# A change to a kernel

A Trainium2 kernel in raw Bass. Each change is traced through the code before it is run; then its result is given, and at the end why.

## The inputs

From the reference program:

~~~python
kernel_name = 'mk_macaron_d1_jaxref_r8_b293f8'
~~~

The reference program's inputs, by name, type and shape:

~~~text
L0_attn_x: float32 [2, 2048, 128]
L0_attn_rope_cos: float32 [508, 4]
L0_attn_rope_sin: float32 [508, 4]
L0_attn_wq: float32 [128, 128]
L0_attn_wk: float32 [128, 128]
L0_attn_wv: float32 [128, 128]
L0_attn_wo: float32 [128, 128]
L0_attn_q_norm_w: float32 [8]
L0_attn_k_norm_w: float32 [8]
L0_ffn_gate_w: float32 [8, 128]
L0_ffn_w_gate: float32 [8, 128, 176]
L0_ffn_w_up: float32 [8, 128, 176]
L0_ffn_w_down: float32 [8, 176, 128]
L0_ffn_sw_gate: float32 [128, 176]
L0_ffn_sw_up: float32 [128, 176]
L0_ffn_sw_down: float32 [176, 128]
L0_ffn_shared_gate_w: float32 [1, 128]
~~~

## The kernel

This version passes the check below. Parts that the changes do not touch are left out, as marked.

~~~python
from contextlib import ExitStack
import concourse.bass as bass
from concourse import mybir
F32 = mybir.dt.float32
F32R = mybir.dt.float32r
BF16 = mybir.dt.bfloat16
ALU = mybir.AluOpType
ACT = mybir.ActivationFunctionType
AX = mybir.AxisListType
P = 128
D = 128
BATCH, SEQ = 2, 2048
T = BATCH * SEQ
NT = T // P
BLK = 512
NB = T // BLK
TPB = BLK // P
BPS = SEQ // BLK
E = 8
I = 176
R = (E + 1) * I
CH = -(-R // P)
TAIL = R - (CH - 1) * P
TAIL_UP = P // 2
assert 0 < TAIL <= TAIL_UP and E * I <= (CH - 1) * P
HEADS, HD = 16, 8
HD1 = HD + 1
BH = BATCH * HEADS
PATCH = 508
KT = SEQ // P
LN_EPS, RMS_EPS = 1e-5, 1e-6
BUFS = 3
# ... lines 33 to 38 stand in the diff
MROW = KR
KS = KR + MR
HALF = P // 2
assert KS <= HALF
HI, LO = 0, 1
PASSES = [(HI, HI), (HI, LO), (LO, HI)]
def flat(a):
    return a[:] if len(a.shape) == 2 else a[:].rearrange("p c d -> p (c d)")
def prime(eng, *sems):
    for s in sems:
        eng.sem_inc(s, PRIME)
def build(nc, x_in, rope_cos, rope_sin, wq, wk, wv, wo, q_norm_w, k_norm_w, gate_w, w_gate, w_up,
# ... lines 51 to 54 left out
    q_rows = nc.dram_tensor("q_rows", (BH, HD, 3, SEQ), BF16).ap()
    k_rows = nc.dram_tensor("k_rows", (BH, HD, 3, SEQ), BF16).ap()
    sum_rows = nc.dram_tensor("sum_rows", (BH, HD1, SEQ), F32).ap()
    comb_rows = [nc.dram_tensor("comb_rows" + tag, (E + 1, T), F32).ap() for tag in ("1", "3")]
    nc.disable_value_cache = True
    with ExitStack() as ctx:
        def sb(name, shape, dt=F32):
            return ctx.enter_context(nc.sbuf_tensor(name, shape, dt))
        def sem(name):
            return ctx.enter_context(nc.semaphore(name))
        ps = ctx.enter_context(nc.psum_tensor("ps", [P, 8, BLK], F32))
        x = sb("x", [P, NT, D])
        stats = sb("stats", [P, NT, 6])
        xnT = [sb("xnT" + part, [P, T], F32R) for part in ("_hi", "_lo")]
        wgate = [sb("wgate" + part, [P, CH * P], F32R) for part in ("_hi", "_lo")]
        wup = [sb("wup" + part, [P, CH * P], F32R) for part in ("_hi", "_lo")]
        wdown = sb("wdown", [P, CH, D])
        ident = sb("ident", [P, P])
        identb = sb("identb", [P, P], BF16)
        block_rows = sb("block_rows", [P, NB, P])
        head_mean = sb("head_mean", [P, HEADS])
        swap = sb("swap", [P, P])
        rank = sb("rank", [P, E])
        gateT = [sb("gateT" + part, [P, P], F32R) for part in ("_hi", "_lo")]
        wqT = [sb("wqT" + part, [P, D], F32R) for part in ("_hi", "_lo")]
        wkT = [sb("wkT" + part, [P, D], F32R) for part in ("_hi", "_lo")]
        wvT = [sb("wvT" + part, [P, D], F32R) for part in ("_hi", "_lo")]
        woT = sb("woT", [P, D])
# ... lines 83 to 90 stand in the diff
        with ExitStack() as weights_ctx:
            raw_w = [weights_ctx.enter_context(nc.sbuf_tensor("raw_" + w, [P, CH * P], F32))
                     for w in ("wgate", "wup")] + [flat(wdown)]
            w_loaded = [sem("ld_" + w) for w in ("wgate", "wup", "wdown")]
            loaded = sem("ld_loaded")
            load_phase(nc, sem, sb, locals())
            norm_phase(nc, sem, "n1", ps, x, stats, xnT, ident, gateT, logits,
                       weights=list(zip(raw_w, (wgate, wup), w_loaded, W_DMAS)),
                       late=((loaded, 16 * 4), (w_loaded[2], 16 * W_DMAS[2])))
        comb_stored = sem("r1_comb_stored")
        routing_phase(nc, sem, "r1", ps, logits, rank, ident, combT, comb_rows[0], comb_stored)
        expert_phase(nc, sem, "e1", ps, x, xnT, wgate, wup, wdown, comb_rows[0], comb_stored, ident,
                     stats=stats)
        norm_phase(nc, sem, "n2", ps, x, stats, xnT, ident)
        qk_loaded = [sem(f"qk_loaded{i}") for i in range(BUFS)]
        qk_stored = [sem(f"qk_stored{i}") for i in range(2)]
        qkv_phase(nc, sem, ps, xnT, (wqT, wkT, wvT), norm_w, head_mean, swap, rope, ident, v,
                  q_rows, k_rows, q_head, k_head, qk_loaded, qk_stored)
        with ExitStack() as sums_ctx:
            def kept(name, shape, dt=F32):
                return sums_ctx.enter_context(nc.sbuf_tensor("at_" + name, shape, dt))
# ... lines 112 to 122 stand in the diff
        expert_phase(nc, sem, "e3", ps, x, xnT, wgate, wup, wdown, comb_rows[1], comb_stored, ident,
                     out_dram=out_dram)
def load_phase(nc, sem, sb, g):
    ps, ident, raw_w = g["ps"], g["ident"], g["raw_w"]
    x_loaded = [sem(f"ld_x_loaded{i}") for i in range(4)]
    consts = sem("ld_consts")
    filled = sem("ld_filled")
    turned = sem("ld_turned")
    copied = sem("ld_copied")
    lows = sem("ld_lows")
    with ExitStack() as tmp:
        def tb(name, shape, dt=F32):
            return tmp.enter_context(nc.sbuf_tensor(name, shape, dt))
        raw = tb("ld_raw", [P, 4, D])
        raw_gate = tb("ld_gate", [E + 1, D])
        raw_rope = tb("ld_rope", [P, 2, TPB, HD // 2])
# ... lines 139 to 142 left out
        first_turned = P - (PATCH - (TPB - 1) * P)
        block = tmp.enter_context(nc.Block())
        @block.sync
        def _(sp):
            sp.dma_start(ident[:], g["c_ident"]).then_inc(consts, 16)
            for i, w in enumerate(("wq", "wk", "wv", "wo")):
                sp.dma_start(raw[:, i, :], g[w]).then_inc(consts, 16)
            sp.dma_start(raw_gate[0:E, :], g["gate_w"]).then_inc(consts, 16)
            sp.dma_start(raw_gate[E:E + 1, :], g["shared_gate_w"]).then_inc(consts, 16)
# ... lines 152 to 156 left out
            for i, t in enumerate(("rope_cos", "rope_sin")):
                head = P - first_turned
                sp.dma_start(raw_rope[first_turned:P, i, 0, :], g[t][0:head, :]).then_inc(consts, 16)
                sp.dma_start(raw_rope[:, i, 1:TPB, :],
                             g[t][head:PATCH, :].rearrange("(n p) d -> p n d", p=P)).then_inc(consts, 16)
            w_loaded, loaded = g["w_loaded"], g["loaded"]
            for i, (routed, shared) in enumerate((("w_gate", "sw_gate"), ("w_up", "sw_up"))):
                sp.dma_start(raw_w[i][:, 0:E * I].rearrange("h (e i) -> h e i", e=E),
                               g[routed].rearrange("e h i -> h e i")).then_inc(w_loaded[i], 16)
                sp.dma_start(raw_w[i][:, E * I:R], g[shared]).then_inc(w_loaded[i], 16)
            tail_up = (CH - 1) * P + TAIL_UP
            sp.dma_start(raw_w[0][:, tail_up:tail_up + TAIL], g["sw_up"][:, I - TAIL:I]).then_inc(w_loaded[0], 16)
            full = E * I // P
            assert full * P == E * I and (CH - full - 1) * P < I <= (CH - full) * P
# ... lines 171 to 175 left out
            sp.dma_start(g["block_rows"][:], g["c_block_rows"]).then_inc(loaded, 16)
# ... lines 177 to 181 left out
        def _(pool):
# ... lines 183 to 185 left out
        def _(act):
# ... lines 187 to 191 left out
        def _(pe):
            pe.wait_ge(consts, 16 * 15)
            for i in range(4):
                pe.transpose(ps[:, i, 0:D], raw[:, i, :], ident[:]).then_inc(turned, 1)
            pe.transpose(ps[:, 4, 0:E + 1], raw_gate[:], ident[0:E + 1, 0:E + 1]).then_inc(turned, 1)
            pe.matmul(ps[:, 5, 0:2], dim_rows[:], raw_nw[:], start=True, stop=True).then_inc(turned, 1)
            for i in range(2):
                for n in range(TPB):
# ... lines 200 to 206 left out
        def _(dve):
# ... lines 208 to 211 left out
            for part in g["gateT"]:
                dve.memset(part[:].bitcast(F32), 0.0)
# ... lines 214 to 218 left out
            for n in range(NT):
                if n % (NT // 4) == 0:
                    dve.wait_ge(x_loaded[n // (NT // 4)], 16)
                dve.bn_stats(g["stats"][:, n, :], g["x"][:, n, :])
            dve.wait_ge(turned, 6)
            small = [(g[w], ps[:, i, 0:D]) for i, w in enumerate(("wqT", "wkT", "wvT"))]
            small.append((g["gateT"], ps[:, 4, 0:E + 1]))
            for parts, made in small:
                dve.tensor_copy(parts[HI][:, 0:made.shape[-1]], made).then_inc(copied, 1)
            dve.tensor_copy(g["woT"][:], ps[:, 3, 0:D]).then_inc(copied, 1)
            dve.tensor_scalar(g["norm_w"][:, 0:1], ps[:, 5, 0:1], float(HD) ** -0.5, None, ALU.mult).then_inc(copied, 1)
# ... lines 230 to 233 left out
            for parts, made in small:
                n = made.shape[-1]
                dve.tensor_tensor(parts[LO][:, 0:n], made, parts[HI][:, 0:n].bitcast(F32), ALU.subtract).then_inc(lows, 1)
# ... lines 237 to 241 left out
def norm_phase(nc, sem, tag, ps, x, stats, xnT, ident, gateT=None, logits=None,
# ... lines 243 to 253 left out
    kept = sem(tag + "_kept")
    TURNED, SCORED, BACK, BANKS = 0, 3, 5, 3
    NE = E + 1
    with ExitStack() as tmp:
        def tb(name, shape):
            return tmp.enter_context(nc.sbuf_tensor(f"{tag}_{name}", shape, F32))
# ... lines 260 to 264 left out
        spread = tb("spread", [P, NT])
# ... lines 266 to 268 left out
        xn = tb("xn", [P, 2, TPB, D])
        scoresT = tb("scoresT", [NE, 2, BLK])
        block = tmp.enter_context(nc.Block())
        @block.vector
        def _(dve):
            even, odd = stats[:, :, 0:3], stats[:, :, 3:6]
            dve.tensor_tensor(total[:], even[:, :, 1], odd[:, :, 1], ALU.add).then_inc(step, 1)
            dve.tensor_tensor(diff[:], even[:, :, 1], odd[:, :, 1], ALU.subtract).then_inc(step, 1)
            dve.tensor_tensor(within[:], even[:, :, 2], odd[:, :, 2], ALU.add).then_inc(step, 1)
            dve.wait_ge(step, 3)
            dve.scalar_tensor_tensor(between[:], diff[:], 0.25, diff[:], ALU.mult, ALU.mult).then_inc(step, 1)
            dve.tensor_scalar(spread[:], within[:], 1.0 / D, LN_EPS, ALU.mult, ALU.add).then_inc(step, 1)
            dve.tensor_scalar(mean[:], total[:], 0.5, None, ALU.mult).then_inc(step, 1)
            dve.wait_ge(step, 6)
            dve.tensor_tensor(var[:], between[:], spread[:], ALU.add).then_inc(step, 1)
            dve.wait_ge(rooted, 1)
            dve.reciprocal(rstd[:], std[:]).then_inc(step, 1)
            dve.wait_ge(step, 8)
            def low(b):
                dve.wait_ge(rounded, b + 1)
                cols = slice(b * BLK, (b + 1) * BLK)
                dve.tensor_tensor(xnT[LO][:, cols], ps[:, TURNED + b % BANKS, :], xnT[HI][:, cols].bitcast(F32),
                                  ALU.subtract).then_inc(rest, 1)
            for b in range(NB):
                if b >= 2:
                    dve.wait_ge(turned, b - 1)
                for j in range(TPB):
                    n = b * TPB + j
                    last = dve.tensor_scalar(xn[:, b % 2, j, :], x[:, n, :], mean[:, n:n + 1], rstd[:, n:n + 1],
                                             ALU.subtract, ALU.mult)
# ... lines 299 to 301 left out
            low(NB - 1)
        @block.tensor
        def _(pe):
# ... lines 305 to 312 left out
            def turn_back(b):
                pe.wait_ge(scored_kept, b + 1)
                if b >= 2:
                    pe.wait_ge(kept, b - 1)
                for j in range(TPB):
# ... lines 318 to 320 left out
            for b in range(NB + 4):
                if b < NB:
# ... lines 323 to 325 left out
                    for j in range(TPB):
                        last = pe.transpose(ps[:, TURNED + b % BANKS, j * P:(j + 1) * P], xn[:, b % 2, j, :], ident[:])
                    last.then_inc(turned, 1)
                if gateT is not None and 2 <= b < NB + 2:
# ... lines 330 to 333 left out
        def _(act):
            act.wait_ge(step, 7)
            act.activation(std[:], var[:], ACT.Sqrt).then_inc(rooted, 1)
            for b in range(NB + 4):
                if b < NB:
                    act.wait_ge(turned, b + 1)
                    act.activation(xnT[HI][:, b * BLK:(b + 1) * BLK], ps[:, TURNED + b % BANKS, :], ACT.Copy).then_inc(rounded, 1)
                if gateT is not None and 2 <= b < NB + 2:
# ... lines 342 to 346 left out
                if 1 <= b < 1 + len(weights):
                    raw, parts, arrived, dmas = weights[b - 1]
                    act.wait_ge(arrived, 16 * dmas)
                    act.activation(flat(parts[HI]), raw[:], ACT.Copy).then_inc(w_rounded, 1)
                if gateT is not None and b >= 4:
                    n = b - 4
                    act.wait_ge(back, n + 1)
                    act.activation(logits[:, n * TPB:(n + 1) * TPB, :],
                                   ps[:, BACK + n % 2, 0:TPB * NE].rearrange("p (n e) -> p n e", e=NE),
                                   ACT.Copy).then_inc(kept, 1)
        @block.gpsimd
# ... lines 358 to 364 stand in the diff
                for one in late:
                    sp.wait_ge(*one)
def routing_phase(nc, sem, tag, ps, logits, rank, ident, combT, comb_rows, comb_stored):
    step = sem(tag + "_step")
    shifted = sem(tag + "_shifted")
    exped = sem(tag + "_exped")
    split = sem(tag + "_split")
    turned = sem(tag + "_turned")
    kept = [sem(f"{tag}_kept{i}") for i in range(2)]
    NE = E + 1
    BANKS = 4
    with ExitStack() as tmp:
        def tb(name, shape, dt=F32):
            return tmp.enter_context(nc.sbuf_tensor(f"{tag}_{name}", shape, dt))
        ex = tb("ex", [P, NT, E])
        ex9 = tb("ex9", [P, NT, 1])
        prob = tb("prob", [P, NT, E])
        key = tb("key", [P, NT, E])
        first = tb("first", [P, NT, E])
        both = tb("both", [P, NT, E])
        rest = tb("rest", [P, NT, E])
        top = tb("top", [P, 6, NT])
        comb = tb("comb", [P, NT, NE])
        block = tmp.enter_context(nc.Block())
        def wide(a):
            return a.unsqueeze(2).broadcast_to([P, NT, E])
        @block.vector
        def _(dve):
# ... lines 393 to 397 left out
            lg = logits[:, :, 0:E]
            then(dve.tensor_reduce(top[:, 0, :], lg, AX.X, ALU.max))
            dve.tensor_tensor(ex[:], lg, wide(top[:, 0, :]), ALU.subtract).then_inc(shifted, 1)
            dve.wait_ge(exped, 2)
            then(dve.tensor_reduce(top[:, 1, :], ex[:], AX.X, ALU.add))
            then(dve.reciprocal(top[:, 2, :], top[:, 1, :]))
            then(dve.tensor_tensor(prob[:], ex[:], wide(top[:, 2, :]), ALU.mult))
            then(dve.tensor_reduce(top[:, 0, :], prob[:], AX.X, ALU.max))
            then(dve.tensor_tensor(key[:], prob[:], wide(top[:, 0, :]), ALU.is_equal))
            then(dve.tensor_tensor(key[:], key[:], rank[:].unsqueeze(1).broadcast_to([P, NT, E]), ALU.mult))
            then(dve.tensor_reduce(top[:, 3, :], key[:], AX.X, ALU.max))
            then(dve.tensor_tensor(first[:], key[:], wide(top[:, 3, :]), ALU.is_equal))
            then(dve.scalar_tensor_tensor(rest[:], first[:], -2.0, prob[:], ALU.mult, ALU.add))
            then(dve.tensor_reduce(top[:, 1, :], rest[:], AX.X, ALU.max))
            then(dve.tensor_tensor(key[:], rest[:], wide(top[:, 1, :]), ALU.is_equal))
            then(dve.tensor_tensor(key[:], key[:], rank[:].unsqueeze(1).broadcast_to([P, NT, E]), ALU.mult))
            then(dve.tensor_reduce(top[:, 3, :], key[:], AX.X, ALU.max))
            then(dve.tensor_tensor(both[:], key[:], wide(top[:, 3, :]), ALU.is_equal))
            then(dve.tensor_tensor(both[:], both[:], first[:], ALU.add))
            then(dve.tensor_tensor(top[:, 4, :], top[:, 0, :], top[:, 1, :], ALU.add))
            then(dve.reciprocal(top[:, 5, :], top[:, 4, :]))
            then(dve.tensor_tensor(both[:], both[:], prob[:], ALU.mult))
            then(dve.tensor_tensor(comb[:, :, 0:E], both[:], wide(top[:, 5, :]), ALU.mult))
            then(dve.tensor_scalar(ex9[:], ex9[:], 1.0, None, ALU.add))
            dve.reciprocal(comb[:, :, E:NE], ex9[:]).then_inc(split, 1)
            for b in range(1, NB, 2):
                dve.wait_ge(turned, b + 1)
                dve.tensor_copy(combT[:, b * BLK:(b + 1) * BLK],
                                ps[0:NE, b % BANKS, :]).then_inc(kept[1], 1)
        @block.scalar
        def _(act):
            act.activation(ex9[:], logits[:, :, E:NE], ACT.Exp, scale=-1.0).then_inc(exped, 1)
            act.wait_ge(shifted, 1)
            act.activation(ex[:], ex[:], ACT.Exp).then_inc(exped, 1)
            for b in range(0, NB, 2):
                act.wait_ge(turned, b + 1)
                act.activation(combT[:, b * BLK:(b + 1) * BLK],
                               ps[0:NE, b % BANKS, :], ACT.Copy).then_inc(kept[0], 1)
        @block.tensor
        def _(pe):
            pe.wait_ge(split, 1)
            for b in range(NB):
                if b >= BANKS:
                    pe.wait_ge(kept[b % 2], (b - BANKS) // 2 + 1)
                for j in range(TPB):
                    last = pe.transpose(ps[0:NE, b % BANKS, j * P:(j + 1) * P], comb[:, b * TPB + j, :], ident[:])
                last.then_inc(turned, 1)
        @block.sync
        def _(sp):
            for n in range(NB // 2):
                cols = slice(2 * n * BLK, 2 * (n + 1) * BLK)
                for i in range(2):
                    sp.wait_ge(kept[i], n + 1)
                sp.dma_start(comb_rows[:, cols], combT[:, cols]).then_inc(comb_stored, 16)
def expert_phase(nc, sem, tag, ps, x, xnT, wgate, wup, wdown, comb_rows, comb_stored, ident, stats=None,
# ... lines 453 to 461 left out
    added = sem(tag + "_added")
    stored = sem(tag + "_stored")
    rows = [P] * (CH - 1) + [TAIL]
    cw_loaded = [sem(f"{tag}_cw_loaded{c}") for c in range(CH)]
    pieces = []
    for c in range(CH):
        cuts = [0] + [r for r in range(1, rows[c]) if (c * P + r) % I == 0] + [rows[c]]
        pieces.append([(a, b, (c * P + a) // I) for a, b in zip(cuts, cuts[1:])])
    with ExitStack() as tmp:
        def tb(name, shape, dt=F32):
            return tmp.enter_context(nc.sbuf_tensor(f"{tag}_{name}", shape, dt))
        cw = tb("cw", [P, CH, BLK])
        silu = tb("silu", [P, 2, BLK])
        part = tb("part", [P, 2, BLK])
        hidden = tb("hidden", [P, 2, BLK])
        yT = tb("yT", [P, BLK])
        block = tmp.enter_context(nc.Block())
        GATE, UP, Y, YT = 0, 2, 6, 7
        def over_blocks(first, turn):
            first()
            for blk in range(NB):
                turn(blk, blk % 2, blk == NB - 1)
        @block.tensor
        def _(pe):
            def up(blk, par, c):
                n, i, cols = blk * CH + c, (par + c) % 2, slice(c * P, (c + 1) * P)
# ... lines 488 to 490 left out
                for bank, w, done in ((GATE, wgate, gated), (UP, wup, upped))[:1 if c == CH - 1 else 2]:
                    for m, (wp, xp) in enumerate(PASSES):
                        last = pe.matmul(ps[:, bank + i, :], w[wp][:, cols], xnT[xp][:, tokens],
                                         start=(m == 0), stop=(m == len(PASSES) - 1))
                    last.then_inc(done, 1)
            def down(blk, par, c):
# ... lines 497 to 499 left out
                pe.matmul(ps[:, Y, :], wdown[0:rows[c], c, :], hidden[0:rows[c], (par + c) % 2, :],
# ... lines 501 to 505 left out
            def turn(blk, par, last):
# ... lines 507 to 516 left out
                pe.wait_ge(added, blk + PRIME)
                for j in range(TPB):
# ... lines 519 to 522 left out
        def _(act):
            def gate(blk, par, c):
# ... lines 525 to 528 left out
                act.activation(silu[0:rows[c], i, :], ps[0:rows[c], GATE + i, :], ACT.Silu).then_inc(silued, 1)
# ... lines 530 to 543 left out
        def _(pool):
            def weigh(blk, par, c):
# ... lines 546 to 550 left out
                pool.tensor_tensor(part[0:rows[c], i, :], silu[0:rows[c], i, :], cw[0:rows[c], c, :],
                                   ALU.mult).then_inc(weighted, 1)
# ... lines 553 to 556 left out
            for it in range(1, NB // 2):
# ... lines 558 to 561 left out
        def _(dve):
            def multiply(blk, par, c):
# ... lines 564 to 571 left out
                dve.tensor_tensor(hidden[0:rows[c], i, :], part[0:rows[c], i, :], up, ALU.mult).then_inc(hidden_ready, 1)
            def first():
                for c in range(3 + TPB):
                    multiply(0, 0, c)
            def turn(blk, par, last):
                for c in range(3 + TPB, CH + 3):
# ... lines 578 to 582 left out
                tiles = x[:, bass.ds(blk * TPB, TPB), :].rearrange("p n d -> p (n d)")
                dve.scalar_tensor_tensor(tiles, ps[:, YT, :], 0.5, tiles, ALU.mult, ALU.add).then_inc(added, 1)
                for j in range(TPB):
                    if not last:
                        multiply(blk + 1, 1 - par, 3 + j)
                    if stats is not None:
                        dve.wait_ge(added, blk + 1 + PRIME)
                        dve.bn_stats(stats[:, bass.ds(blk * TPB + j, 1), :].rearrange("p n s -> p (n s)"),
                                     x[:, bass.ds(blk * TPB + j, 1), :].rearrange("p n d -> p (n d)"))
            prime(dve, added)
            over_blocks(first, turn)
        @block.sync
        def _(sp):
# ... lines 596 to 599 left out
            def turn(blk, last):
# ... lines 601 to 604 left out
                if out_dram is not None:
                    sp.wait_ge(added, blk + 1 + PRIME)
                    sp.dma_start(out_dram[:, bass.ds(blk * TPB, TPB), :],
                                 x[:, bass.ds(blk * TPB, TPB), :]).then_inc(stored, 16)
            sp.wait_ge(comb_stored, 16 * (NB // 2))
            for c in range(CH):
                load(0, c)
            for blk in range(0, NB - 1):
                turn(blk, False)
            turn(NB - 1, True)
            if out_dram is not None:
                sp.wait_ge(stored, 16 * NB)
def qkv_phase(nc, sem, ps, xnT, weights, norm_w, head_mean, swap, rope, ident, v, q_rows, k_rows,
              q_head, k_head, qk_loaded, stored):
    projected = sem("qk_projected")
# ... lines 620 to 625 left out
    inverted = sem("qk_inverted")
    widened = sem("qk_widened")
    spread = sem("qk_spread")
# ... lines 629 to 638 left out
    turned_blocks = [b * BPS + BPS - 1 for b in range(BATCH)]
    ORDER = turned_blocks + [n for n in range(NB) if n not in turned_blocks]
    FIRST_DONE = max(ORDER.index(n) for n in range(BPS))
    assert FIRST_DONE + BUFS <= NB
# ... lines 643 to 646 left out
    FACTORS = 2 * TPB * HEADS
    with ExitStack() as tmp:
        def tb(name, shape, dt=F32):
            return tmp.enter_context(nc.sbuf_tensor("qk_" + name, shape, dt))
# ... lines 651 to 653 left out
        inv = tb("inv", [P, FACTORS])
# ... lines 655 to 657 left out
        parts = tb("parts", [P, 2, 2, 3, BLK], BF16)
        block = tmp.enter_context(nc.Block())
        @block.tensor
        def _(pe):
            def project(m):
                cols = ORDER[m] * BLK
                for i in range(2):
                    if m >= 2:
                        pe.wait_ge(normed, 2 * (m - 2) + i + 1)
                    for n, (wp, xp) in enumerate(PASSES):
                        last = pe.matmul(ps[:, QK + 2 * (m % 2) + i, :], weights[i][wp][:], xnT[xp][:, cols:cols + BLK],
                                         start=(n == 0), stop=(n == len(PASSES) - 1))
                    last.then_inc(projected, 1)
            def project_v(m):
                if m >= 1:
                    pe.wait_ge(v_kept, m)
                for j in range(TPB):
                    tokens = slice(ORDER[m] * BLK + j * P, ORDER[m] * BLK + (j + 1) * P)
                    for n, (xp, wp) in enumerate(PASSES):
                        last = pe.matmul(ps[:, V, j * D:(j + 1) * D], xnT[xp][:, tokens], weights[2][wp][:],
                                         start=(n == 0), stop=(n == len(PASSES) - 1))
                last.then_inc(v_projected, 1)
            def mean(m):
                if m >= 1:
                    pe.wait_ge(rooted, m)
                for i in range(2):
                    pe.wait_ge(squared, 2 * m + i + 1)
                    for j in range(TPB):
                        at = (i * TPB + j) * HEADS
# ... lines 687 to 689 left out
            def spread_back(m, i):
# ... lines 691 to 695 left out
                for j in range(TPB):
                    last = pe.transpose(ps[:, BACK[i], j * P:(j + 1) * P], rstd[:, m % 2, i, j * P:(j + 1) * P], ident[:])
                last.then_inc(spread, 1)
# ... lines 699 to 707 left out
            for m in range(NB):
                mean(m)
                if m < NB - 1:
# ... lines 711 to 713 left out
                if m < NB - 1:
# ... lines 715 to 718 left out
        def _(act):
            def square(m, i):
                act.wait_ge(projected, 2 * m + i + 1)
                act.activation(sq[:, m % 2, i, :], ps[:, QK + 2 * (m % 2) + i, :], ACT.Square).then_inc(squared, 1)
            def keep_v(m):
                act.wait_ge(v_projected, m + 1)
                b, n = divmod(ORDER[m], BPS)
                act.activation(v[:, b, :, n * TPB:(n + 1) * TPB, :].rearrange("p h t d -> p t h d"),
                               ps[:, V, :].rearrange("p (t h d) -> p t h d", t=TPB, h=HEADS),
# ... lines 728 to 732 left out
            for m in range(NB):
                act.wait_ge(meaned, m + 1)
                if m >= 1:
                    act.wait_ge(inverted, m)
                act.activation(root[:], ps[:, MEAN, 0:FACTORS], ACT.Sqrt, bias=eps[:]).then_inc(rooted, 1)
                if m < NB - 1:
                    square(m + 1, 0)
                act.wait_ge(inverted, m + 1)
                for i in range(2):
                    act.activation(rstd[:, m % 2, i, :].rearrange("p (n d) -> p n d", d=HD),
                                   inv[:, i * TPB * HEADS:(i + 1) * TPB * HEADS].unsqueeze(2).broadcast_to([P, TPB * HEADS, HD]),
                                   ACT.Copy).then_inc(widened, 1)
                if m < NB - 1:
                    square(m + 1, 1)
                for i in range(2):
                    act.wait_ge(spread, 2 * m + i + 1)
                    act.activation(rstd[:, m % 2, i, :], ps[:, BACK[i], :], ACT.Copy).then_inc(spread_kept, 1)
                if m < NB - 1:
                    keep_v(m + 1)
                for i in range(2):
# ... lines 753 to 755 left out
                    act.activation(parts[:, m % 2, i, 0, :], qn[:, m % 2, i, :], ACT.Copy).then_inc(part0, 1)
        @block.vector
        def _(dve):
            def split(m):
                par = m % 2
                for i in range(2):
                    dve.wait_ge(part0, 2 * m + i + 1)
                    dve.tensor_tensor(left[:, par, i, :], qn[:, par, i, :], parts[:, par, i, 0, :],
                                      ALU.subtract).then_inc(rest1, 1)
                for i in range(2):
                    dve.wait_ge(rest1, 2 * m + i + 1)
                    dve.tensor_copy(parts[:, par, i, 1, :], left[:, par, i, :]).then_inc(part1, 1)
            dve.memset(eps[:], RMS_EPS).then_inc(eps_set, 1)
            for m in range(NB):
# ... lines 770 to 773 left out
                dve.reciprocal(inv[:], root[:]).then_inc(inverted, 1)
                if m >= 1:
                    split(m - 1)
                for i in range(2):
                    dve.wait_ge(spread_kept, 2 * m + i + 1)
                    dve.scalar_tensor_tensor(qn[:, par, i, :], ps[:, QK + 2 * par + i, :], norm_w[:, i:i + 1],
                                             rstd[:, par, i, :], ALU.mult, ALU.mult).then_inc(normed, 1)
                if m < len(turned_blocks):
                    for i in range(2):
                        dve.wait_ge(normed, 2 * m + i + 1)
                        dve.tensor_tensor(left[:, par, i, :], qn[:, par, i, :], rope[:, 0, :], ALU.mult).then_inc(cosed, 1)
                    for i in range(2):
                        dve.wait_ge(swapped, 2 * m + i + 1)
                        dve.tensor_tensor(rstd[:, par, i, :], ps[:, SWAP, :], rope[:, 1, :], ALU.mult).then_inc(sined, 1)
                    for i in range(2):
                        dve.wait_ge(cosed, 2 * m + i + 1)
                        dve.wait_ge(sined, 2 * m + i + 1)
                        dve.tensor_tensor(qn[:, par, i, :], left[:, par, i, :], rstd[:, par, i, :],
                                          ALU.add).then_inc(roped, 1)
            split(NB - 1)
        @block.gpsimd
        def _(pool):
            for m in range(NB):
                for i in range(2):
                    pool.wait_ge(part1, 2 * m + i + 1)
                    pool.tensor_tensor(parts[:, m % 2, i, 2, :], left[:, m % 2, i, :], parts[:, m % 2, i, 1, :],
                                       ALU.subtract).then_inc(part2, 1)
        @block.sync
        def _(sp):
            for m in range(NB):
                b, n = divmod(ORDER[m], BPS)
                for i, rows in enumerate((q_rows, k_rows)):
                    sp.wait_ge(part2, 2 * m + i + 1)
                    heads = rows[b * HEADS:(b + 1) * HEADS, :, :, n * BLK:(n + 1) * BLK]
                    sp.dma_start(heads.rearrange("h d j t -> (h d) j t"), parts[:, m % 2, i, :, :]).then_inc(stored[m % 2], 16)
                if m == FIRST_DONE:
# ... lines 810 to 816 stand in the diff
def load_head(sp, q, k, q_rows, k_rows, loaded):
    for base in (HALF, 0):
        for part in range(3):
            first = PAIRS.index((part, 0))
            times = 3 - part
            rows = slice(base + first * HD, base + (first + times) * HD)
            same = q_rows[:, part, :].unsqueeze(0).broadcast_to([times, HD, SEQ])
            sp.dma_start(q[rows, :], same).then_inc(loaded, 16)
            sp.dma_start(k[rows, :], k_rows[:, 0:times, :].rearrange("d j t -> j d t")).then_inc(loaded, 16)
SUM_DMAS = BPS
ROWS_OF_BATCH = HEADS * BPS
def load_sums(sp, b, sum_rows, o, den, loaded):
    heads = sum_rows[b * HEADS:(b + 1) * HEADS]
    sp.dma_start(den[b * ROWS_OF_BATCH:(b + 1) * ROWS_OF_BATCH, :],
                 heads[:, HD, :].rearrange("h (n t) -> h n t", n=BPS)).then_inc(loaded, 16)
# ... lines 832 to 848 stand in the diff
    max_found = sem("at_max_found")
    max_split = sem("at_max_split")
    max_zeroed = sem("at_max_zeroed")
    max_placed = sem("at_max_placed")
    scored = sem("at_scored")
    exped = sem("at_exped")
    weighed = sem("at_weighed")
    values_placed = sem("at_values_placed")
    sums_kept = sem("at_sums_kept")
    def turned_at(h):
        return 0 if isinstance(h, int) and h == 0 else 1 + (h - 1) * ENTRIES + 4 * (TURN_MAXIMA + 1)
    def entry(h, g, c, last=False):
        return 1 + h * ENTRIES + g * CHUNKS + c + (1 if g > TURN_MAXIMA and not last else 0)
    def bank(i, g, c, last=False):
        return (1 + i * ENTRIES + g * CHUNKS + c + (1 if g > TURN_MAXIMA and not last else 0)) % SRING
    def turned_bank(i):
        return (1 + (i - 1) * ENTRIES + 4 * (TURN_MAXIMA + 1)) % SRING
    with ExitStack() as tmp:
        mx = [kept(f"mx{i}", [P, KT, 2]) for i in range(BUFS)]
        neg = [kept(f"neg{i}", [P, KT]) for i in range(BUFS)]
        res = kept("res", [P, KT])
        zero = kept("zero", [P, KT])
        mparts = [kept(f"mparts{i}", [P, MR, KT], BF16) for i in range(BUFS)]
        mrows = kept("mrows", [MR * KT, P], BF16)
        sums = kept("sums", [P, BLK])
        o = kept("o", [P, BPS, BLK])
        den = kept("den", [P, BLK])
        inv = kept("inv", [P, BLK])
        prob = tmp.enter_context(nc.sbuf_tensor("at_prob", [P, PROBS, CHUNKS, BLK], F32))
        block = tmp.enter_context(nc.Block())
        S, M, O = 0, SRING, SRING + 2 * MRING
        @block.gpsimd
        def _(pool):
# ... lines 882 to 884 left out
            def split(h, i):
# ... lines 886 to 889 left out
                pool.tensor_tensor(mparts[i][:, 0, :], neg[i][:], zero[:], ALU.add).then_inc(max_split, 1)
                pool.wait_ge(max_split, at + 1)
                pool.tensor_tensor(res[:], neg[i][:], mparts[i][:, 0, :], ALU.subtract).then_inc(max_split, 1)
                pool.wait_ge(max_split, at + 2)
                pool.tensor_tensor(mparts[i][:, 1, :], res[:], zero[:], ALU.add).then_inc(max_split, 1)
                pool.wait_ge(max_split, at + 3)
                pool.tensor_tensor(mparts[i][:, 2, :], res[:], mparts[i][:, 1, :], ALU.subtract).then_inc(max_split, 1)
            def replace(h, i):
                pool.wait_ge(weighed, (h + 1) * KT + PRIME)
# ... lines 899 to 916 left out
        def _(sp):
            def place_maxima(h, i):
                sp.wait_ge(exped, turned_at(h) + 1)
                sp.dma_start(q[i][MROW:MROW + MR, :], mrows[:]).then_inc(max_placed, 16)
            def store_sums(h):
                sp.wait_ge(sums_kept, h + 1 + PRIME)
                for c in range(CHUNKS):
                    cols = slice(c * BLK, (c + 1) * BLK)
                    sp.dma_start(sum_rows[h][:, cols], sums[32 * c:32 * c + HD1, :]).then_inc(sums_stored, 16)
            def turn(h, i):
                place_maxima(h + 1, (i + 1) % BUFS)
                sp.wait_ge(weighed, (h + 1) * KT + PRIME)
# ... lines 929 to 934 stand in the diff
            for it in range(0, BH // BUFS - 1):
                for i in range(BUFS):
                    turn(it * BUFS + i, i)
            for h in range((BH // BUFS - 1) * BUFS, BH):
                if h < BH - BUFS:
                    turn(h, h % BUFS)
                else:
                    if h < BH - 1:
                        place_maxima(h + 1, (h + 1) % BUFS)
                    store_sums(h)
                if h == BH - 2:
                    load_sums(sp, 0, sum_rows, o, den, o_loaded[0])
        @block.scalar
        def _(act):
            def exps(h, i, g, last=False):
                for c in range(CHUNKS):
                    act.wait_ge(scored, entry(h, g, c, last) + 1)
                    act.activation(prob[:, g % PROBS, c, :], ps[:, S + bank(i, g, c, last), :], ACT.Exp).then_inc(exped, 1)
            def keep_sums(h):
                act.wait_ge(weighed, (h + 1) * KT + PRIME)
                act.wait_ge(sums_stored, 16 * SUM_DMAS * h + PRIME)
                act.activation(sums[:], ps[:, O, :], ACT.Copy).then_inc(sums_kept, 1)
            def keep_maxima(h, bank_at):
# ... lines 958 to 960 left out
                act.activation(mrows[:], ps[0:MR * KT, S + bank_at, 0:P], ACT.Copy).then_inc(exped, 1)
            def turn(h, i, last=False):
                for g in range(1, KT):
                    if not (isinstance(h, int) and h == 0 and g < PROBS):
                        act.wait_ge(weighed, h * KT + max(g - PROBS, -1) + 1 + PRIME)
                    exps(h, i, g, last)
                    if g == TURN_MAXIMA and not last:
                        keep_maxima(h + 1, turned_bank(i + 1))
                if not last:
                    act.wait_ge(weighed, (h + 1) * KT - PROBS + 1 + PRIME)
# ... lines 971 to 981 left out
        def _(pe):
            def maxima(h, i, j):
# ... lines 984 to 986 left out
                at = M + 2 * (j // 2 % MRING) + j % 2
# ... lines 988 to 994 left out
            def turn_maxima(h, i, bank_at):
                free(turned_at(h))
                pe.wait_ge(max_split, (h + 1) * VSTEPS)
                pe.matmul(ps[0:MR * KT, S + bank_at, 0:P], mparts[i][:].rearrange("p a t -> p (a t)"), identb[:],
                          start=True, stop=True).then_inc(scored, 1)
            def scores(h, i, g, c, last=False):
                free(entry(h, g, c, last))
                pe.matmul(ps[:, S + bank(i, g, c, last), :], k[i][0:KS, g * P:(g + 1) * P],
                          q[i][0:KS, c * BLK:(c + 1) * BLK], start=True, stop=True).then_inc(scored, 1)
            def weigh(h, i, g, last=False):
# ... lines 1005 to 1008 left out
                for c in range(CHUNKS):
                    last = pe.matmul(ps[32 * c:32 * c + 32, O, :], vals[i][:, g, :], prob[:, g % PROBS, c, :],
                                     start=(g == 0), stop=(g == KT - 1), skip_group_check=True)
                last.then_inc(weighed, 1)
            def turn(h, i, loads=None, last=False):
                nxt, far = (i + 1) % BUFS, (i + AHEAD) % BUFS
                for g in range(1, KT + 1):
                    if g == LAG + 1 and loads is not None:
                        pe.wait_ge(qk_loaded[far], 16 * LOAD_DMAS * loads)
                    if g == KT and not last:
                        pe.wait_ge(max_placed, 16 * (h + 2))
                    for c in range(CHUNKS):
                        if g < KT:
                            scores(h, i, g, c, last)
                        elif not last:
                            pe_next(h, nxt, c, i)
                        if g <= LAG and not last:
                            maxima(h + 1, nxt, (KT - LAG + g - 1) * CHUNKS + c)
                        elif g > LAG and loads is not None:
                            maxima(h + AHEAD, far, (g - LAG - 1) * CHUNKS + c)
# ... lines 1029 to 1034 stand in the diff
                          q[nxt][0:KS, c * BLK:(c + 1) * BLK], start=True, stop=True).then_inc(scored, 1)
            prime(pe, weighed)
            for h in range(AHEAD):
                pe.wait_ge(qk_loaded[h], 16 * LOAD_DMAS)
                for j in range(STEPS if h == 0 else (KT - LAG) * CHUNKS):
                    maxima(h, h, j)
                    if h == 1 and j == 3 * CHUNKS:
                        turn_maxima(0, 0, 0)
            pe.wait_ge(max_placed, 16)
            for c in range(CHUNKS):
                scores(0, 0, 0, c)
            for it in range(0, TURNS // BUFS):
                for i in range(BUFS):
                    turn(it * BUFS + i, i, loads=it + 1 + (i + AHEAD) // BUFS)
# ... lines 1049 to 1051 left out
        def _(dve):
            def reduce(h, i, j):
                dve.wait_ge(max_scored, h * PAIRS_OF_HEAD + j + 1)
                at = M + 2 * (j % MRING)
# ... lines 1056 to 1063 left out
                dve.wait_ge(max_reduced, (h + 1) * PAIRS_OF_HEAD)
                if not (isinstance(h, int) and h < BUFS):
                    dve.wait_ge(max_split, (h - BUFS + 1) * VSTEPS)
                dve.tensor_reduce(neg[i][:], mx[i][:], AX.X, ALU.max, negate=True).then_inc(max_found, 1)
            for j in range(2):
                reduce(0, 0, j)
            for h in range(BUFS):
                turn(h, h)
            for it in range(1, TURNS // BUFS):
                for i in range(BUFS):
                    turn(it * BUFS + i, i)
            for h in range(TURNS, BH):
# ... lines 1076 to 1138 stand in the diff
        "L0_ffn_shared_gate_w"]
def _constants():
    import numpy as np
    row = np.arange(P)
    col = np.arange(CH * P)
    expert = np.tile(np.arange(E + 1), 3)
    return {
        "ident": np.eye(P, dtype=np.float32),
        "expert_rows": (expert[:, None] == col[None, :] // I).astype(np.float32),
        "block_rows": np.stack([row[:, None] == (b * HEADS + row[None, :] // HD) * BPS + n
                                for b in range(BATCH) for n in range(BPS)], axis=1).astype(np.float32),
        "dim_rows": (np.arange(HD)[:, None] == row[None, :] % HD).astype(np.float32),
# ... lines 1151 to 1156 left out
        "rank": np.tile(np.arange(E, 0, -1, dtype=np.float32), (P, 1)),
    }
def kernel(**inputs):
# ... lines 1160 to 1172 left out
    args.append(nc.dram_tensor("out_0_dram", (BATCH, SEQ, D), F32, kind="ExternalOutput").ap())
# ... lines 1174 to 1176 left out
~~~

## The check

Each version is built for the chip and then run in the instruction-level simulator with its race detector on. The run must end, and the outputs must be finite and agree with the reference within bounds. A version can fail by a data race, a semaphore race, a deadlock, NaN or inf, wrong values, a read of memory that it has not written, or a refusal by the build. The simulator fills memory that was never written with NaN and refuses most reads of bytes that still belong to an earlier tile. The race detector takes semaphore waits and drains, with what follows from them, as order. Queue order serves between TensorE's matmuls and transposes, except in the row-tile case below; on another engine it does not order a compute instruction's write after an earlier compute instruction's read, whatever the distance. It also counts as data races, when nothing orders them, two engines on one PSUM bank and 32-partition quadrant, reads included; two matmuls from different row tiles of one tiling mode into one bank and quadrant; and two Pool instructions in which different Q7 cores both read or both write the same 16 partitions, the cores being counted from each operand's start partition. A wait on an engine's compute instruction covers its earlier compute instructions. Most reads of SBUF or PSUM bytes last written under another tensor's name are refused, padding included.

## Change 1, to the kernel above

~~~diff
--- before.py
+++ after.py
@@ -33,6 +33,7 @@
 PROBS = 4
 W_DMAS = (3, 2, 3)
 PRIME = 1
+W_PIECE = 208
 PAIRS = [(0, 0), (0, 1), (0, 2), (1, 0), (1, 1), (2, 0)]
 KR = len(PAIRS) * HD
 MR = 3
@@ -83,8 +84,8 @@
         norm_w = sb("norm_w", [P, 2])
         rope = sb("rope", [P, 2, BLK])
         logits = sb("logits", [P, NT, E + 1])
-        combT = sb("combT", [E + 1, T])
         v = sb("v", [P, BATCH, HEADS, KT, HD])
+        combT = v[0:E + 1].rearrange("p b h t d -> p (b h t d)")
         q_head = [sb(f"q_head{i}", [P, SEQ], BF16) for i in range(BUFS)]
         k_head = [sb(f"k_head{i}", [P, SEQ], BF16) for i in range(BUFS)]
         vals = [sb(f"vals{i}", [P, KT, 32]) for i in range(BUFS)]
@@ -112,11 +113,13 @@
             sums_stored = sem("sums_stored")
             o_loaded = [sem(f"o_loaded{b}") for b in range(BATCH)]
             inverted = sem("inverted")
+            oT = kept("oT", [P, 2, BLK])
+            done = [sem("op_" + name) for name in ("spread", "divided", "projected", "added")]
             o, den, inv = attention_phase(nc, sem, kept, ps, v, identb, q_head, k_head, vals, q_rows,
                                           k_rows, qk_loaded, qk_stored, sum_rows, sums_stored,
-                                          o_loaded, inverted)
-            output_phase(nc, sem, ps, x, stats, woT, block_rows, sum_rows, sums_stored, o, den, inv,
-                         o_loaded, inverted)
+                                          o_loaded, inverted, x, stats, woT, block_rows, oT, done)
+            output_phase(nc, ps, x, stats, woT, block_rows, sum_rows, sums_stored, o, den, inv,
+                         o_loaded, inverted, oT, done)
         norm_phase(nc, sem, "n3", ps, x, stats, xnT, ident, gateT, logits)
         comb_stored = sem("r3_comb_stored")
         routing_phase(nc, sem, "r3", ps, logits, rank, ident, combT, comb_rows[1], comb_stored)
@@ -358,7 +361,10 @@
         def _(pool):
             for i, (raw, parts, _, _) in enumerate(weights):
                 pool.wait_ge(w_rounded, i + 1)
-                pool.tensor_tensor(flat(parts[LO]), raw[:], flat(parts[HI]).bitcast(F32), ALU.subtract)
+                for c in range(0, CH * P, W_PIECE):
+                    cols = slice(c, c + W_PIECE)
+                    pool.tensor_tensor(flat(parts[LO])[:, cols], raw[:, cols], flat(parts[HI])[:, cols].bitcast(F32),
+                                       ALU.subtract)
         if late is not None:
             @block.sync
             def _(sp):
@@ -810,7 +816,7 @@
                     for i in range(2):
                         sp.wait_ge(stored[i], 16 * 2 * len(range(i, m + 1, 2)))
                 h = m - FIRST_DONE
-                if 0 <= h < BUFS:
+                if h == 0:
                     load_head(sp, q_head[h], k_head[h], q_rows[h], k_rows[h], qk_loaded[h])
 LOAD_DMAS = 12
 assert PAIRS == [(a, b) for a in range(3) for b in range(3 - a)]
@@ -832,17 +838,18 @@
     for n in range(BPS):
         sp.dma_start(o[:, n, :], heads[:, 0:HD, n * BLK:(n + 1) * BLK]).then_inc(loaded, 16)
 def attention_phase(nc, sem, kept, ps, v, identb, q, k, vals, q_rows, k_rows, qk_loaded, qk_stored,
-                    sum_rows, sums_stored, o_loaded, inverted):
+                    sum_rows, sums_stored, o_loaded, inverted, x, stats, woT, block_rows, oT, done):
     CHUNKS = SEQ // BLK
     STEPS = KT * CHUNKS
     PAIRS_OF_HEAD = STEPS // 2
     ENTRIES = STEPS + 1
-    AHEAD, LAG = 2, 9
+    AHEAD, LAG = 2, 11
     TURNS = BH - AHEAD
     SRING = 3
     MRING = 2
     VSTEPS = 4
-    TURN_MAXIMA = LAG + 3
+    TURN_MAXIMA = LAG + 2
+    OUT_FROM = KT - 2 * BPS
     assert TURNS % BUFS == 0 and BUFS * ENTRIES % SRING == 0 and PAIRS_OF_HEAD % MRING == 0
     max_scored = sem("at_max_scored")
     max_reduced = sem("at_max_reduced")
@@ -929,6 +936,8 @@
                 load_head(sp, q[i], k[i], q_rows[h + BUFS], k_rows[h + BUFS], qk_loaded[i])
                 store_sums(h)
             prime(sp, sums_stored)
+            for h in range(1, BUFS):
+                load_head(sp, q[h], k[h], q_rows[h], k_rows[h], qk_loaded[h])
             for i in range(2):
                 sp.wait_ge(qk_stored[i], 16 * NB)
             place_maxima(0, 0)
@@ -1029,6 +1038,12 @@
                     if g == TURN_MAXIMA and not last:
                         turn_maxima(h + 1, nxt, turned_bank(i + 1))
                     weigh(h, i, g - 1, last)
+                    if last and g >= OUT_FROM:
+                        blk, part = divmod(g - OUT_FROM, 2)
+                        if part == 0:
+                            output_spread(pe, blk, ps, M, block_rows, inv, inverted, done)
+                        else:
+                            output_project(pe, blk, ps, M, oT, woT, done)
             def pe_next(h, nxt, c, i):
                 free(entry(h + 1, 0, c))
                 pe.matmul(ps[:, S + bank(i + 1, 0, c), :], k[nxt][0:KS, 0:P],
@@ -1076,63 +1091,70 @@
                 turn(h, h % BUFS, last=(h == BH - 1))
             dve.wait_ge(o_loaded[0], 16 * (1 + BPS))
             dve.reciprocal(inv[0:ROWS_OF_BATCH, :], den[0:ROWS_OF_BATCH, :]).then_inc(inverted, 1)
+            for blk in range(BPS + 1):
+                if blk < BPS:
+                    output_divide(dve, blk, ps, M, o, oT, done)
+                if blk >= 1:
+                    output_add(dve, blk - 1, ps, M, x, stats, done)
     return o, den, inv
-def output_phase(nc, sem, ps, x, stats, woT, block_rows, sum_rows, sums_stored, o, den, inv, o_loaded,
-                 inverted):
-    spread = sem("op_spread")
-    divided = sem("op_divided")
-    projected = sem("op_projected")
-    added = sem("op_added")
-    SPREAD, OUT = 0, 2
+def rows_of(blk):
+    b = blk // BPS
+    return slice(b * ROWS_OF_BATCH, (b + 1) * ROWS_OF_BATCH)
+def output_spread(pe, blk, ps, bank, block_rows, inv, inverted, done):
+    spread, divided, _, _ = done
+    pe.wait_ge(inverted, blk // BPS + 1)
+    if blk >= 2:
+        pe.wait_ge(divided, blk - 1)
+    pe.matmul(ps[:, bank + blk % 2, :], block_rows[rows_of(blk), blk, :], inv[rows_of(blk), :],
+              start=True, stop=True).then_inc(spread, 1)
+def output_project(pe, blk, ps, bank, oT, woT, done):
+    _, divided, projected, added = done
+    pe.wait_ge(divided, blk + 1)
+    if blk >= 2:
+        pe.wait_ge(added, blk - 1)
+    for j in range(TPB):
+        last = pe.matmul(ps[:, bank + 2 + blk % 2, j * D:(j + 1) * D], oT[:, blk % 2, j * P:(j + 1) * P], woT[:],
+                         start=True, stop=True)
+    last.then_inc(projected, 1)
+def output_divide(dve, blk, ps, bank, o, oT, done):
+    spread, divided, projected, _ = done
+    dve.wait_ge(spread, blk + 1)
+    if blk >= 2:
+        dve.wait_ge(projected, blk - 1)
+    dve.tensor_tensor(oT[:, blk % 2, :], o[:, blk % BPS, :], ps[:, bank + blk % 2, :], ALU.mult).then_inc(divided, 1)
+def output_add(dve, blk, ps, bank, x, stats, done):
+    _, _, projected, added = done
+    dve.wait_ge(projected, blk + 1)
+    tiles = x[:, blk * TPB:(blk + 1) * TPB, :].rearrange("p n d -> p (n d)")
+    dve.tensor_tensor(tiles, ps[:, bank + 2 + blk % 2, :], tiles, ALU.add).then_inc(added, 1)
+    dve.wait_ge(added, blk + 1)
+    for j in range(blk * TPB, (blk + 1) * TPB):
+        dve.bn_stats(stats[:, j, :], x[:, j, :])
+def output_phase(nc, ps, x, stats, woT, block_rows, sum_rows, sums_stored, o, den, inv, o_loaded,
+                 inverted, oT, done):
     with ExitStack() as tmp:
-        oT = tmp.enter_context(nc.sbuf_tensor("op_oT", [P, 2, BLK], F32))
         o_second = tmp.enter_context(nc.sbuf_tensor("op_o_second", [P, BPS, BLK], F32))
         block = tmp.enter_context(nc.Block())
-        def rows(blk):
-            b = blk // BPS
-            return slice(b * ROWS_OF_BATCH, (b + 1) * ROWS_OF_BATCH)
         @block.sync
         def _(sp):
             sp.wait_ge(sums_stored, 16 * SUM_DMAS * BH + PRIME)
             load_sums(sp, 1, sum_rows, o_second, den, o_loaded[1])
         @block.vector
         def _(dve):
-            for blk in range(NB + 1):
-                if blk == BPS:
-                    dve.wait_ge(o_loaded[1], 16 * (1 + BPS))
-                    dve.reciprocal(inv[rows(blk), :], den[rows(blk), :]).then_inc(inverted, 1)
+            dve.wait_ge(o_loaded[1], 16 * (1 + BPS))
+            dve.reciprocal(inv[rows_of(BPS), :], den[rows_of(BPS), :]).then_inc(inverted, 1)
+            for blk in range(BPS, NB + 1):
                 if blk < NB:
-                    dve.wait_ge(spread, blk + 1)
-                    if blk >= 2:
-                        dve.wait_ge(projected, blk - 1)
-                    sums = (o, o_second)[blk // BPS][:, blk % BPS, :]
-                    dve.tensor_tensor(oT[:, blk % 2, :], sums, ps[:, SPREAD + blk % 2, :], ALU.mult).then_inc(divided, 1)
-                if blk >= 1:
-                    n = blk - 1
-                    dve.wait_ge(projected, n + 1)
-                    tiles = x[:, n * TPB:(n + 1) * TPB, :].rearrange("p n d -> p (n d)")
-                    dve.tensor_tensor(tiles, ps[:, OUT + n % 2, :], tiles, ALU.add).then_inc(added, 1)
-                    dve.wait_ge(added, n + 1)
-                    for j in range(n * TPB, (n + 1) * TPB):
-                        dve.bn_stats(stats[:, j, :], x[:, j, :])
+                    output_divide(dve, blk, ps, 0, o_second, oT, done)
+                if blk > BPS:
+                    output_add(dve, blk - 1, ps, 0, x, stats, done)
         @block.tensor
         def _(pe):
-            for blk in range(NB + 1):
+            for blk in range(BPS, NB + 1):
                 if blk < NB:
-                    pe.wait_ge(inverted, blk // BPS + 1)
-                    if blk >= 2:
-                        pe.wait_ge(divided, blk - 1)
-                    pe.matmul(ps[:, SPREAD + blk % 2, :], block_rows[rows(blk), blk, :], inv[rows(blk), :],
-                              start=True, stop=True).then_inc(spread, 1)
-                if blk >= 1:
-                    n = blk - 1
-                    pe.wait_ge(divided, n + 1)
-                    if n >= 2:
-                        pe.wait_ge(added, n - 1)
-                    for j in range(TPB):
-                        last = pe.matmul(ps[:, OUT + n % 2, j * D:(j + 1) * D], oT[:, n % 2, j * P:(j + 1) * P], woT[:],
-                                         start=True, stop=True)
-                    last.then_inc(projected, 1)
+                    output_spread(pe, blk, ps, 0, block_rows, inv, inverted, done)
+                if blk > BPS:
+                    output_project(pe, blk - 1, ps, 0, oT, woT, done)
 _INS = ["L0_attn_x", "L0_attn_rope_cos", "L0_attn_rope_sin", "L0_attn_wq", "L0_attn_wk", "L0_attn_wv",
         "L0_attn_wo", "L0_attn_q_norm_w", "L0_attn_k_norm_w", "L0_ffn_gate_w", "L0_ffn_w_gate",
         "L0_ffn_w_up", "L0_ffn_w_down", "L0_ffn_sw_gate", "L0_ffn_sw_up", "L0_ffn_sw_down",
~~~

### Trace

1. Hunks in order.
 - `W_PIECE = 208` is a new constant.
 - `combT` is no longer a tensor of its own; it is a view of `v[0:E + 1]`.
 - `oT` moves into `sums_ctx`, and the four `done` semaphores are now made beside it, before `attention_phase`. Both phases receive them.
 - In `norm_phase`, the Pool subtraction of the weights is cut into column pieces.
 - `qkv_phase` loads only head 0. Heads 1 and 2 load at the start of attention's sync stream.
 - `LAG` goes from 9 to 11, `TURN_MAXIMA` from 12 to 13, and `OUT_FROM = KT - 2 * BPS` is new.
 - In the last turn PE also issues `output_spread`/`output_project` on banks M..M+3 (3 to 6). DVE issues `output_divide`/`output_add` for blocks 0 to 3.
 - `output_phase` keeps blocks 4 to 7 on banks 0 to 3.

2. `combT` as a view. `v` holds 2·16·16·8 = 4096 elements per partition, which equals T, so `combT[:, b * BLK:(b + 1) * BLK]` keeps its indices. Does anything still need `v` when it is overwritten? In r1 `v` has no values yet. The DMA that reads `combT` is covered by `sp.wait_ge(comb_stored, 16 * (NB // 2))` in e1, before qkv's `keep_v` writes. In r3 attention has finished with `v`. The tensor name is the same for write and read. This closes.

3. Space. `combT` gives back 16 KiB per partition. `oT` (4 KiB) now lives through attention, where it did not before. The net there is a reduction, and in the output phase `oT` merely has another owner.

4. Pool pieces. CH·P = 13·128 = 1664 = 8·208, so there is no ragged piece. Columns are disjoint and every operand starts at partition 0, so each Q7 core keeps its own 16 partitions. `pool.wait_ge(w_rounded, i + 1)` precedes all eight. This closes.

5. Head loads. ORDER is [3, 7, 0, 1, 2, 4, 5, 6], so FIRST_DONE = 4. At m = 4 SP waits for `stored[0]` at 96 and `stored[1]` at 64, all the increments issued so far on each, so batch 0's rows have landed. The loads of heads 1 and 2 follow later on the same SP stream and read batch 0 rows only; the stores possibly still in flight are those of blocks 5 and 6, in batch 1. PE waits `qk_loaded[1]` at 192 in its prologue, and for head 2 `16 * LOAD_DMAS * loads` with loads = 0 + 1 + 2 // 3 = 1. This closes.

6. LAG and TURN_MAXIMA. For g = 1, `maxima` of h+1 takes step (16 − 11)·4 = 20; for g = 11 it ends at 63. For g = 12 to 16, head h+2 takes steps 0 to 19. The prologue gives head 1 (16 − 11)·4 = 20 steps, and `j == 3 * CHUNKS` = 12 is still reached. `turned_at(h + 1)` = 1 + 65h + 56, exactly after g = 13's four chunks (entries 1 + 65h + 0..55); g = 14 starts one later through `g > TURN_MAXIMA`. The ring stays consistent.

7. Can the turn of the maxima block? At g = 13 PE has issued pairs 0 to 3 of h+2 before `turn_maxima`. Pairs 2 and 3 need pairs 0 and 1 reduced. The body of DVE's turn is partly left out, but the opening `for j in range(2): reduce(0, 0, j)` suggests that two pairs run ahead of the `neg` reduction. Pairs 0 and 1 are then read without needing anything later from PE. No cycle is visible there.

8. Bank use of the output code in the last turn. With SRING = 3, M = 3 and O = 7, so `output_spread` writes 3 and 4 and `output_project` writes 5 and 6. The last turn issues no maxima (`g <= LAG and not last`, and no loads). DVE's last reads of banks 3 to 6 come before its `reciprocal(...).then_inc(inverted, 1)`, and `pe.wait_ge(inverted, 1)` covers them. Scores stay in banks 0 to 2. No collision is found.

9. Can `inverted` reach 1 while PE stands at g = 8 of turn 31? SP's h = 30 step needs `sums_kept` 32, the prime included, hence `weighed` for heads 0 to 30, all before turn 31. Then `load_sums(sp, 0, ...)` raises `o_loaded[0]` to 80 and DVE inverts. Nothing in that chain needs PE past g = 8.

10. First trips of the output in turn 31, OUT_FROM = 16 − 8 = 8. g = 8: blk 0, spread. g = 9: blk 0, project, waits `divided` 1; DVE divides block 0 after `spread` 1. g = 10: spread 1. g = 11: project 1, waits `divided` 2. g = 12: spread 2, waits `divided` 1. g = 13: project 2, waits `divided` 3 and `added` 1. DVE's order divide 0, divide 1, add 0, divide 2 meets these. g = 14: spread 3. g = 15: project 3, waits `divided` 4 and `added` 2. DVE runs divide 3 after add 1, so it proceeds. All four blocks are finished at g = 15.

11. Last trip. The loop is `for g in range(1, KT + 1)`, so g = 16 also runs: it must, since `weigh(h, i, g - 1, last)` does group 15 there. After that weigh, the guard `if last and g >= OUT_FROM` is true with no upper bound. `divmod(16 - 8, 2)` = (4, 0), so `output_spread(pe, 4, ...)` is issued. The values 8 to 16 are nine, one more than 2·BPS = 8.

12. What does that call wait for? `pe.wait_ge(inverted, blk // BPS + 1)` with blk = 4 is `inverted >= 2`. In attention DVE increments `inverted` once, for batch 0's rows. Its loop `for blk in range(BPS + 1)` issues no further reciprocal. The second increment is `dve.reciprocal(inv[rows_of(BPS), :], ...)` in `output_phase`, in another `nc.Block()`.

13. Can DVE get into that block while PE is stuck? The kernel uses the end of a block as the join of its engines: for example n3's DVE and r3's `exped` activation read data of the former phase without a semaphore of that phase among the printed lines. On that reading PE never leaves attention's block, DVE never starts the second reciprocal, and the wait is never met. If the engines were not joined, block 4's spread would still be issued twice: `spread` would reach 5 from the copy in bank 3, and `output_divide(dve, 4, ps, 0, ...)` could read bank 0 before or during its own matmul. So the kernel is not saved either way.

14. Does anything fail sooner? `rows_of(4)` is 64:128 for both `block_rows` and `inv`, so the extra matmul is a legal instruction and the build has no shape reason to object. `output_project`'s operands are full 128-partition fp32, as before. `output_add` waits for `added` before `bn_stats`, and `oT[:, blk % 2]` is protected by `projected >= blk - 1`. No race is met before turn 31's end.

15. Weighing. The alias, the head loads, the new lag and the bank reuse all close. The certain fault is the ninth trip of the inserted PE code: at g = 16 of head 31 PE waits for `inverted` to reach 2, which only the following block supplies. It is met on every schedule, after all attention work. The forecast is a hang.

Verdict before the run: it deadlocks (chance of passing: 4 in 100).

### Result

The version deadlocked.

~~~text
DeadlockException: Deadlock detected!
simulate(): machine quiescent with 5 timeline(s) still parked — deadlock:
  Core 0: PL waits for ACT, ACT waits for PL.
  Core 0: PL is stuck at I-22020 (EventSemaphore, just after kernel.py:903): barrier_Pool_Activation_PE_DVE_SP_gather (Sem96) is 3 and must be >= 4. ACT I-22116 (Drain, just before kernel.py:339) would add 1, but comes 1 instruction after I-22012, where ACT is stuck; 16 more instructions would add to it.
  Core 0: ACT is stuck at I-22012 (EventSemaphore, just after kernel.py:965): barrier_Pool_Activation_PE_DVE_SP_release (Sem97) is 0 and must be >= 1. PL I-22021 (EventSemaphore) would add 4, but comes 1 instruction after I-22020, where PL is stuck; 4 more instructions would add to it.
  Core 0: SP is stuck at I-22018 (EventSemaphore, just before kernel.py:836): barrier_Pool_Activation_PE_DVE_SP_release (Sem97) is 0 and must be >= 1. PL I-22021 (EventSemaphore) would add 4, but comes 1 instruction after I-22020, where PL is stuck; 4 more instructions would add to it.
  Core 0: DVE is stuck at I-22016 (EventSemaphore, just before kernel.py:1145): barrier_Pool_Activation_PE_DVE_SP_release (Sem97) is 0 and must be >= 1. PL I-22021 (EventSemaphore) would add 4, but comes 1 instruction after I-22020, where PL is stuck; 4 more instructions would add to it.
  Core 0: PE is stuck at I-19821 (EventSemaphore, just before kernel.py:1108): inverted (Sem194) is 1 and must be >= 2. DVE I-22034 (Reciprocal, kernel.py:1145) would add 1, but comes 2 instructions after I-22016, where DVE is stuck.
~~~

## Trying a fix

Steps 11 to 13 found this fault. PE is parked at `inverted` (Sem194), 1 against 2, the wait of `output_spread(pe, 4, ...)` at g = 16. DVE's Reciprocal I-22034 lies behind the block's barrier. The repair must end the inserted calls at block 3 and keep `weigh` of group 15.

~~~diff
--- before.py
+++ after.py
@@ -1039,5 +1039,5 @@
                         turn_maxima(h + 1, nxt, turned_bank(i + 1))
                     weigh(h, i, g - 1, last)
-                    if last and g >= OUT_FROM:
+                    if last and OUT_FROM <= g < KT:
                         blk, part = divmod(g - OUT_FROM, 2)
                         if part == 0:
~~~

The guard now admits g = 8 to 15: eight trips, blocks 0 to 3, each spread and projected once, matching DVE's four divides and adds. The output block then starts with all four counts at 4 and issues block 4 once. The remaining risk is a race that the hang hid, such as r3's write of the `combT` view over `v`. The trace found that closed, though some lines are left out. Chance of passing: 85 in 100.

The patched version passed the check.

The run confirms that bounding the guard removes the deadlock, and that no race or wrong value lay behind it under this check; the patched version was not run on a chip. The patch cures the fault: it drops one surplus call, adds no wait and gives up no overlap or part of the change. A test `blk < BPS` after the `divmod` would do the same. The other hunks passed only together, so none is proven alone.

## Why change 1 failed

A wait that stands before the barrier ending a block needs its increment before that barrier too. The rule comes from the code and the message. Before the change, PE's wait for the second inversion and DVE's second reciprocal stood in one block, and `if blk < NB:` bounded the spreads. A chip would hang as well: the Trainium skill's page on debugging hangs names unsatisfiable semaphore waits as a cause (not run).

The trace in hindsight. The forecast was right. Steps 11 and 12 decided it, and both hold.

Step 13 inferred from other phases that the end of a block joins the engines; the message's gather and release semaphores settle that. The message also settles step 9, as the first inversion did happen. Step 7 rested on DVE lines left out and a guess from the opening reductions; PE reaching the final wait shows that this turn of the maxima did not block in the run. The second outcome in step 13, `spread` reaching 5 from bank 3, assumed engines that are not joined, and the patched version does not issue that extra matmul.

To carry over. When work of a later block is slotted into the trips of an existing loop, count the guarded trips against the calls intended, the last trip included, and check that every wait of each call has its increment before the barrier that ends the block.
